# A change to a kernel

A Trainium2 kernel in raw Bass. Each change is traced through the code before it is run; then its result is given, and at the end why.

## The inputs

From the reference program:

~~~python
kernel_name = 'mk_prb_d1_jaxref_r8_d39e0a'
_drawn_inputs = setup_inputs
def setup_inputs(seed: int=0):
    np.random.seed(seed)
    _w = jnp.asarray
    def _L0_attn_setup():
        import jax, jax.numpy as jnp
        import numpy as np
        NUM_BUCKETS = 63
        def _rp_bucket(N):
            rel = jnp.arange(N)[None, :] - jnp.arange(N)[:, None]
            half = NUM_BUCKETS // 2
            return (jnp.clip(rel, -half, half) + half).astype(jnp.int32)
        key = jax.random.key(seed)
        ks = jax.random.split(key, 7)
        B, N, C, H = (4, 128, 128, 16)
        hd = C // H
        g = lambda k, shp, sc: jax.random.normal(k, shp, jnp.float32) * sc
        return {'x': g(ks[0], (B, N, C), 1.0), 'w_qkv': g(ks[1], (3 * C, C), C ** (-0.5)), 'w_proj': g(ks[2], (C, C), C ** (-0.5)), 'b_proj': jnp.zeros((C,), jnp.float32), 'rpe_q_table': g(ks[3], (H, hd, NUM_BUCKETS), 0.02), 'rpe_k_table': g(ks[4], (H, hd, NUM_BUCKETS), 0.02), 'rpe_v_table': g(ks[5], (H, NUM_BUCKETS, hd), 0.02)}
    _L0_attn_in = _L0_attn_setup()
    def _L0_ffn_setup():
        import jax, jax.numpy as jnp
        import numpy as np
        E = 64
        K = 6
        CAP = 64
        ROUTE_SCALE = 1.0
        key = jax.random.key(seed)
        ks = jax.random.split(key, 9)
        B, S, D, I = (2, 128, 128, 88)
        SI = 2 * I
        s = 0.02
        return {'x': jax.random.normal(ks[0], (B, S, D), jnp.float32), 'gate_w': jax.random.normal(ks[1], (E, D), jnp.float32) * s, 'gate_b': jnp.zeros((E,), jnp.float32), 'w1': jax.random.normal(ks[2], (E, I, D), jnp.float32) * s, 'w2': jax.random.normal(ks[3], (E, D, I), jnp.float32) * s, 'w3': jax.random.normal(ks[4], (E, I, D), jnp.float32) * s, 'ws1': jax.random.normal(ks[5], (SI, D), jnp.float32) * s, 'ws2': jax.random.normal(ks[6], (D, SI), jnp.float32) * s, 'ws3': jax.random.normal(ks[7], (SI, D), jnp.float32) * s}
    _L0_ffn_in = _L0_ffn_setup()
    _d = {'L0_attn_x': _L0_attn_in['x'], 'L0_attn_w_qkv': _L0_attn_in['w_qkv'], 'L0_attn_w_proj': _L0_attn_in['w_proj'], 'L0_attn_b_proj': _L0_attn_in['b_proj'], 'L0_attn_rpe_q_table': _L0_attn_in['rpe_q_table'], 'L0_attn_rpe_k_table': _L0_attn_in['rpe_k_table'], 'L0_attn_rpe_v_table': _L0_attn_in['rpe_v_table'], 'L0_ffn_gate_w': _L0_ffn_in['gate_w'], 'L0_ffn_gate_b': _L0_ffn_in['gate_b'], 'L0_ffn_w1': _L0_ffn_in['w1'], 'L0_ffn_w2': _L0_ffn_in['w2'], 'L0_ffn_w3': _L0_ffn_in['w3'], 'L0_ffn_ws1': _L0_ffn_in['ws1'], 'L0_ffn_ws2': _L0_ffn_in['ws2'], 'L0_ffn_ws3': _L0_ffn_in['ws3']}
    _x0 = _d['L0_attn_x']
    _d['L0_attn_x'] = jax.random.normal(jax.random.fold_in(jax.random.key(seed), 1), (4, 1024, 128), dtype=_x0.dtype)
    del _x0
    return _d
def setup_inputs(seed=0):
    import zlib
    import numpy as np
    out = dict(_drawn_inputs(seed))
    spreads = {'L0_attn_b_proj': (0.0, 0.367), 'L0_ffn_gate_b': (0.0, 0.8)}
    factors = {'L0_attn_rpe_q_table': 39.96,
     'L0_attn_rpe_k_table': 64.0,
     'L0_attn_rpe_v_table': 16.493,
     'L0_ffn_gate_w': 8.0,
     'L0_ffn_w1': 8.0,
     'L0_ffn_w2': 8.0,
     'L0_ffn_w3': 8.0,
     'L0_ffn_ws1': 8.0,
     'L0_ffn_ws2': 8.0,
     'L0_ffn_ws3': 8.0}
    for name, (base, spread) in spreads.items():
        noise = np.random.default_rng([zlib.crc32(name.encode()), seed]).standard_normal(out[name].shape)
        drawn = base * np.exp(spread * noise) if base else spread * noise
        out[name] = jnp.asarray(drawn.astype(out[name].dtype))
    for name, factor in factors.items():
        out[name] = (out[name] * factor).astype(out[name].dtype)
    return out
~~~

## The kernel

This version passes the check below. Parts that the changes do not touch are left out, as marked.

~~~python
from contextlib import ExitStack
import concourse.bass as bass
from concourse import mybir
F32 = mybir.dt.float32
BF16 = mybir.dt.bfloat16
I32 = mybir.dt.int32
ALU = mybir.AluOpType
ACT = mybir.ActivationFunctionType
AX = mybir.AxisListType
P = 128
COMBOS = 6
K_PART = [0, 0, 1, 1, 0, 2]
Q_PART = [0, 1, 0, 1, 2, 0]
TILE = 32
WIN = 3 * TILE
SPAN = 6 * TILE
REACH = SPAN + P - 1
VARS = 2
DIST = 4 * TILE - 1
ROW_M = 64
ROW_L = 73
ROW_K = 73
ROWS = 79
FAR = ROWS - ROW_M
LOW = DIST - 1
DROW = 1024 + 128
SLOTS = 16
LAG = 6
RING = 5
BIG = 1.0e30
def wait(eng, sem, value):
    if not isinstance(value, int) or value > 0:
        eng.wait_ge(sem, value)
def span(lo, hi, half):
    lo, hi = max(lo, 512 * half), min(hi, 512 * half + 512)
    return (lo, hi) if lo < hi else None
def value_variant(r):
    return 1 if r <= -2 else 0
def value_kind(variant, s):
    if variant == 0:
        return 0
    if variant == 1:
        return 1
    r = {2: -1, 3: 4}.get(variant, variant - 4)
    return None if abs(s - r) <= 1 else (0 if s < r else 1)
def program(nc, x, wqkvg, w_proj, b_proj, rk_far, rq_far, rk_dist, rq_dist, rv_rows, rv_far,
            gate_b, w13, w2, ws1, ws3, ws2, ident_c, tri_c, kconst_c, vmask_c, slot_c, out):
    B, N, C = x.shape
    T = B * N
    NB = T // P
    G = T // 512
    H = 16
    HD = C // H
    HEADS = B * H
    NJ = N // P
    E = gate_b.shape[1]
    I = w13.shape[3]
    QUADS = E // 4
    assert (T // 512) % 2 == 0 and QUADS % 2 == 0
    SC = float(HD) ** -0.5
    CAP = 64
    hm = 30
    LISTS = 21
    ctx = ExitStack()
    with ctx:
        def sb(name, shape, dt=F32):
            return ctx.enter_context(nc.sbuf_tensor(name, shape, dt))
        def sem(name):
            return ctx.enter_context(nc.semaphore(name))
        def dram(name, shape, dt=F32):
            return nc.dram_tensor(name, shape, dt, kind="Internal").ap()
# ... lines 72 to 81 left out
        acc_d = dram("acc_d", [T + P, C])
        yb_d = dram("yb_d", [E * CAP, C])
        X = sb("X", [P, NB, C])
        XNA = sb("XNA", [P, NB, C])
        VR = sb("VR", [P, B, NJ, H, HD])
        TV = sb("TV", [P, H, VARS, HD])
        PT = sb("PT", [P, TILE + NJ * N + TILE])
# ... lines 89 to 93 left out
        WT = sb("WT", [P, 3, 2 * N])
# ... lines 95 to 99 left out
        WP = sb("WP", [P, NJ, SPAN])
        TOE = sb("TOE", [P, SPAN, HD])
# ... lines 102 to 113 left out
        tiles = E // 2
        tok_i = sb("tok_i", [P, 3, tiles], I32)
        tok_f = sb("tok_f", [P, 4, tiles])
        tcol = sb("tcol", [P, NB])
        KT = sb("KT", [P, CAP + T // 8])
# ... lines 119 to 124 left out
        LG = LGt[:, :].rearrange("p (a e) -> p a e", e=E)
        def cut(t, at, shape, dt=F32):
            n = 1
            for s in shape[1:]:
                n *= s
            w = n if dt == F32 else n // 2
            a = t[:, at:at + w]
            if dt != F32:
                a = a.bitcast(dt)
            names = " ".join("abcd"[:len(shape) - 1])
            kw = {"abcd"[k]: shape[k + 1] for k in range(len(shape) - 1)}
            return (a.rearrange(f"p ({names}) -> p {names}", **kw) if len(shape) > 2 else a), at + w
        at = 0
        QB = NB // 4
# ... lines 139 to 144 left out
        KR, CR = WPf[:, 0:512], WPf[:, 512:N]
        QP0, fz = cut(PT, fz, [P, 3, 512], BF16)
        QP = [QP0]
        KP = [cut(TOEf, 0, [P, 3, 512], BF16)[0]]
        CP = [cut(TOEf, 768, [P, 3, 512], BF16)[0]]
# ... lines 150 to 162 left out
        CT = WTf[:, 2 * N:3 * N].rearrange("p (a n) -> p a n", a=2)
# ... lines 164 to 203 left out
        SETS = len(W13)
        assert 8 * I == 704
        XBT = [TOEf[:, 256 * p:256 * p + 256] for p in range(2)]
        EH = [TOEf[0:I, 512 + 256 * p:768 + 256 * p] for p in range(2)]
        EG = [dq_e[0:I, 256 * p:256 * p + 256] for p in range(2)]
        EY = [dq_s[:, 512 * p:512 * p + 256].rearrange("p (a n) -> p a n", n=P) for p in range(2)]
        Y = XNA
        PS = ctx.enter_context(nc.psum_tensor("PS", [P, 8, 512], F32))
        MISC = PS[:, 6:8, :].rearrange("p a b -> p (a b)")
# ... lines 213 to 234 left out
        rows_out, y_in, acc_added, acc_in = sem("rows_out"), [sem(f"y_in{n}") for n in range(4)], sem("acc_added"), sem("acc_in")
# ... lines 236 to 238 left out
        s1_ready, s1_read, s2_ready, s2_read = (
            sem("s1_ready"), sem("s1_read"), sem("s2_ready"), sem("s2_read"))
# ... lines 241 to 245 left out
        win_in, toe_in, toe_out = [sem("win_in0"), sem("win_in1")], sem("toe_in"), sem("toe_out")
        y_psum, ym_ready = sem("y_psum"), sem("ym_ready")
        v_ready, pv_done, o_copied, fin_psum, on_ready = (
            sem("v_ready"), sem("pv_done"), sem("o_copied"), sem("fin_psum"), sem("on_ready"))
        ex_T, ex_Tc, ex_h, ex_silu, ex_g, ex_y, ex_yc, ex_out = (
            sem("ex_T"), sem("ex_Tc"), sem("ex_h"),
            sem("ex_silu"), sem("ex_g"), sem("ex_y"), sem("ex_yc"), [sem("ex_out0"), sem("ex_out1")])
# ... lines 253 to 259 left out
        def live(h, c):
            return c is None or 0 <= h < HEADS
        def iterations(eng, body):
            for h in range(-4, hm):
                body(0, h, True)
            yield
            for h in range(hm, HEADS + 2):
                body(0, h, True)
        def routing(h):
            q, j = divmod(h + 3, 6)
            return (q, j) if 0 <= q < 4 else (None, None)
        def after(g, count, n=1):
            return not isinstance(g, int) or g + n < count
        def projected(h, s):
            early = G * (HEADS - H) // HEADS
            return {(HEADS, 10): range(0, early // 2), (HEADS + 1, 0): range(early // 2, early),
                    (None, None): range(early, G)}.get((h, s), ())
        def load_w13(eng, e):
            k = e % SETS
            eng.dma_start(W13[k].rearrange("p (j a) w i -> p j (a w i)", j=2),
                          w13.rearrange("p (j m) w i -> p j m (w i)", j=2)[:, :, 2 * e:2 * e + 2, :].rearrange("p j a n -> p j (a n)")
                          ).then_inc(w13_in[k], 16)
        def load_w2(eng, e):
            k = e % SETS
            eng.dma_start(W2[k][0:I, :, :].rearrange("p (j a) c -> p j (a c)", j=2),
                          w2.rearrange("i (j m) c -> i j m c", j=2)[:, :, 2 * e:2 * e + 2, :].rearrange("i j a c -> i j (a c)")
                          ).then_inc(w2_in[k], 16)
        def batch_of(h):
            b = h // H
            return b if isinstance(h, int) else nc.s_assert_within(
                b, 0, B - 1, skip_runtime_bounds_check_because="the loops' heads are below HEADS")
        def rows(t, offset, pattern):
            return bass.AP(t.tensor, offset, pattern)
        QUERIES = 16 * 4
        KEYS = 16 * 3
        STORES = 16 * (3 + 3 + 4)
        ZEROS = 16 * 3
        ACC_ZEROS = 16 * ((T + P) // (2 * (C + E)))
        ROWS_OUT = 16 * (G + 4)
        block = ctx.enter_context(nc.Block())
        @block.sync
        def _(sp):
            def parts_out(dst, src, part, sem_):
                for n in range(0, COMBOS, 2):
                    a, b = part[n], part[n + 1]
                    s = src[:, a:a + 1, :].ap
                    view = bass.AP(src.tensor, src[:, a:a + 1, :].offset,
                                   [list(s[0]), [(b - a) * src.ap[1][0], 2], list(s[-1])])
                    sp.dma_start(dst[:, n:n + 2, :], view).then_inc(sem_, 16)
            xv = x.rearrange("b (j p) c -> p (b j) c", p=P)
            for g in range(4):
                n = NB // 4
                sp.dma_start(X[:, n * g:n * g + n, :], xv[:, n * g:n * g + n, :]).then_inc(x_in, 16)
            for dst, src in ((tres[:, 0, :], rk_dist), (tres[:, 1, :], rq_dist), (ident[:, :], ident_c)):
                sp.dma_start(dst, src).then_inc(tabs_in, 16)
            for dst, src in ((wq_s, wqkvg), (ws1_s, ws1), (ws3_s, ws3), (wp[:, :], w_proj),
                             (cqk[:, 0, :], rk_far), (cqk[:, 1, :], rq_far)):
                sp.dma_start(dst, src).then_inc(w_in, 16)
            sp.dma_start(ws2_s[0:I], ws2.rearrange("c i d -> i c d")).then_inc(w_in, 16)
            sp.dma_start(rvr_s, rv_rows.rearrange("m h d -> m (h d)")).then_inc(w_in, 16)
            sp.dma_start(rev_s, rows(ident_c, 3, [[1, P], [1, P]])).then_inc(w_in, 16)
            sp.dma_start(bp_s, b_proj.partition_broadcast(P)).then_inc(w_in, 16)
            sp.dma_start(gb_s, gate_b.partition_broadcast(P)).then_inc(w_in, 16)
# ... lines 323 to 329 left out
            edge = (REACH - DIST) // 2
            for lo, n, src in ((0, edge, Z[0:edge, 0:C]), (edge, DIST, Ym[0:DIST, 0:C]), (edge + DIST, edge, Ym[0:edge, C:2 * C])):
                sp.dma_start(toe_d[:, lo:lo + n, :].rearrange("h m d -> m h d"),
                             src.rearrange("p (h d) -> p h d", h=H)).then_inc(toe_out, 16)
            sp.dma_start(dq_d[:, 0:N], Z[:, :]).then_inc(zeros_out, 16)
            sp.dma_start(dq_d[:, N:DROW], Z[:, 0:P]).then_inc(zeros_out, 16)
            sp.dma_start(zero_d, Z[0:3, 0:N // 2].bitcast(BF16)).then_inc(zeros_out, 16)
            def stores(g, p, k2):
                tok = bass.ds(g * 512, 512)
                sp.wait_ge(q_cut, g + 1)
                parts_out(q_stack[:, :, tok], QP[p], Q_PART, stacks_out[p])
                sp.wait_ge(k_cut, g + 1)
                parts_out(k_stack[:, :, tok], KP[p], K_PART, stacks_out[p])
                sp.wait_ge(c_cut, g + 1)
                for m in range(2):
                    sp.dma_start(q_far[:, 3 * m:3 * m + 3, tok], CP[p][16 * m:16 * m + 16, :, :]).then_inc(stacks_out[p], 16)
                    sp.dma_start(k_far[:, 3 * m:3 * m + 3, tok], CP[p][32 + 16 * m:48 + 16 * m, :, :]).then_inc(stacks_out[p], 16)
# ... lines 347 to 352 left out
            sp.wait_ge(toe_out, 48)
            sp.wait_ge(pads_set, 2)
            sp.wait_ge(psum_zeroed, 1)
            def load_queries(h):
                r, b, hh = h % RING, h // H, h % H
                tok = slice(b * N, b * N + N)
                sp.dma_start(Qs[0:48, r, :], q_stack[hh * HD:hh * HD + HD, :, tok].rearrange("d n t -> (d n) t")).then_inc(stack_in[r], 16)
                sp.dma_start(tab[0:48, r, :, :],
                             tab_stack[hh * HD:hh * HD + HD, :, :, :].rearrange("d n v p -> (d n) v p")).then_inc(stack_in[r], 16)
                sp.dma_start(Qs[ROW_M:ROW_M + 3, r, :], zero_d).then_inc(stack_in[r], 16)
                sp.dma_start(Qs[ROW_M + 6:ROW_M + 12, r, :], q_far[hh, :, tok]).then_inc(stack_in[r], 16)
            def load_keys(h):
                r, b, hh = h % RING, h // H, h % H
                tok = slice(b * N, b * N + N)
                sp.dma_start(Ks[0:48, r, :], k_stack[hh * HD:hh * HD + HD, :, tok].rearrange("d n t -> (d n) t")).then_inc(keys_in[r], 16)
                for m, row in ((0, ROW_M + 3), (1, ROW_M + 12)):
                    sp.dma_start(Ks[row:row + 3, r, :], k_far[hh, 3 * m:3 * m + 3, tok]).then_inc(keys_in[r], 16)
            def load_results(n):
                sp.dma_start(Y[:, 8 * n:8 * n + 8, :], yb_d[n * 1024:(n + 1) * 1024, :].rearrange("(a p) c -> p a c", p=P)).then_inc(y_in[n], 16)
            def shear(p, part):
                return rows(aj_d, (3 * p + part) * P * N + TILE - 1, [[N - 1, TILE], [TILE * N, 4], [1, N]])
            def window_in(h, part):
                sp.wait_ge(s2_read, SLOTS * h + 8 * part + 8)
                if part == 0:
                    wait(sp, y_psum, h)
                base = PT[:, 4 * part * (N + P):4 * part * (N + P) + SPAN]
                src = rows(base, base.offset, [list(base.ap[0]), [N + P, 4], [1, SPAN]])
                sp.dma_start(WP[:, 4 * part:4 * part + 4, :], src).then_inc(win_in[part], 16)
            def iteration(i, c, peeled):
                h = 4 * i + c
                on = lambda n: (not peeled) or 0 <= c + n < HEADS
                if on(-1):
                    window_in(h - 1, 0)
                    own = toe_d[bass.ds((h - 1) % H, 1), 0:SPAN, :].rearrange("a v d -> a (v d)")
                    sp.dma_start(TOE[:, :, :].rearrange("p a b -> p (a b)"),
                                 rows(own, own.offset, [[HD, P], [1, SPAN * HD]])).then_inc(toe_in, 16)
                if on(3):
                    sp.wait_ge(dq_out, 16 * (h + 4))
                    wait(sp, aj_parts, 2 * h + 6)
                    sp.dma_start(dq_s[:, :], rows(dq_d, 1, [[DROW + 1, P], [1, N]])).then_inc(dq_in, 16)
                if on(0):
                    sp.wait_ge(mparts_ready, h + 1)
                    for n in range(3):
                        sp.dma_start(Qs[ROW_M + n:ROW_M + n + 1, h % RING, :].rearrange("p (c j) -> p c j", j=TILE),
                                     mparts[:, n, :]).then_inc(mrow_in, 16)
                if on(4):
                    wait(sp, s2_ready, SLOTS * h)
                    load_queries(h + 4)
                if on(-1):
                    window_in(h - 1, 1)
                if on(2):
                    t = h + 2
                    sp.wait_ge(aj_out, 16 * (t + 1))
                    wait(sp, s2_ready, SLOTS * h)
                    for part in range(3):
                        sp.dma_start(WTb[TILE * part:TILE * part + TILE, t % 3, :, :, :].rearrange("p s j n -> p s (j n)"),
                                     shear(t % 2, part)).then_inc(wt_in[t % 3], 16)
                if on(4):
                    load_keys(h + 4)
                if h - hm in (3, 9, 15):
                    load_results((h - hm + 3) // 6)
                if 0 <= h < (T + P) // (2 * (C + E)):
                    n = 2 * (C + E)
                    sp.wait_ge(exb_zeroed, 1)
                    sp.dma_start(acc_d.rearrange("(p a) c -> p (a c)", p=P)[:, n * h:n * h + n],
                                 exb[:, :, :].rearrange("p a c -> p (a c)")).then_inc(acc_zeroed, 16)
                if 0 <= h < G:
                    sp.dma_start(xn_d[h * 512:(h + 1) * 512, 0:C].rearrange("(a p) c -> p a c", p=P),
                                 XNA[:, 4 * h:4 * h + 4, :]).then_inc(rows_out, 16)
                if 0 <= h + 2 < 24 and (h + 2) % 6 == 0:
                    q = (h + 2) // 6
# ... lines 424 to 426 left out
                if on(3):
# ... lines 428 to 431 left out
                    sp.dma_start(aj_d[t % 2].rearrange("n p x -> p n x"), ajp[:, :, :, :].rearrange("p n j d -> p n (j d)")).then_inc(aj_out, 16)
                if 0 <= h - (hm - SETS + 1) < SETS - 1:
                    e = h - (hm - SETS + 1)
                    sp.wait_ge(rows_out, ROWS_OUT)
                    sp.wait_ge(tabs_out, 96)
# ... lines 437 to 444 left out
            next(steps)
            sp.wait_ge(y_psum, hm - 1)
            load_w13(sp, SETS - 1)
            load_w2(sp, SETS - 1)
            for e in range(QUADS):
                if e + SETS < QUADS:
                    sp.wait_ge(ex_h, e + 1)
                    load_w13(sp, e + SETS)
                    sp.wait_ge(ex_y, e + 1)
                    load_w2(sp, e + SETS)
                sp.wait_ge(ex_yc, e + 1)
                sp.dma_start(yb_d[e * 4 * CAP:(e + 1) * 4 * CAP, :].rearrange("(a p) c -> p a c", p=P), EY[e % 2]
                             ).then_inc(ex_out[e % 2], 16)
            for p in range(2):
                sp.wait_ge(ex_out[p], 16 * (QUADS // 2))
            load_results(0)
            for _ in steps:
                pass
            for r in range(RING):
                sp.wait_ge(stack_in[r], QUERIES * len(range(r, HEADS, RING)))
                sp.wait_ge(keys_in[r], KEYS * len(range(r, HEADS, RING)))
            sp.wait_ge(dq_out, 16 * HEADS)
            ov = out.rearrange("b (j p) c -> p (b j) c", p=P)
            for g in range(G):
# ... lines 469 to 472 left out
        def _(pool):
# ... lines 474 to 485 left out
            def group(g, p, k2):
                def gstep(ins, k):
                    ins.then_inc(cut_step, 1)
                    pool.wait_ge(cut_step, g * 4 + k)
                pool.wait_ge(kf_ready, g + 1)
                gstep(pool.tensor_tensor(KR, KF, KP[p][:, 0, :], ALU.subtract), 1)
                gstep(pool.tensor_tensor(KP[p][:, 1, :], KR, zero_row, ALU.add), 2)
                gstep(pool.tensor_tensor(KR, KR, KP[p][:, 1, :], ALU.subtract), 3)
                pool.tensor_tensor(KP[p][:, 2, :], KR, zero_row, ALU.add).then_inc(k_cut, 1)
                pool.wait_ge(c_half, g + 1)
                gstep(pool.tensor_tensor(CR[0:64, :], CR[0:64, :], CP[p][0:64, 1, :], ALU.subtract), 4)
                pool.tensor_tensor(CP[p][0:64, 2, :], CR[0:64, :], zero_row[0:64, :], ALU.add).then_inc(c_cut, 1)
            for g in range(G):
                group(g, g % 2, g // 2)
            def dispatch(e):
                k = e % SETS
                for a in range(2):
                    n = 2 * e + a
                    pool.indirect_dma_start(
                        out=XB[k][:, a, :], out_offset=None, in_=xn_d,
                        in_offset=bass.IndirectOffsetOnAxis(ap=tok_i[:, 0, n:n + 1], axis=0),
                        bounds_check=T - 1, oob_is_err=False,
                    ).then_inc(xb_in[k], 16)
            def combine(n):
                pool.wait_ge(y_in[n // 8], 16)
                for half in range(2):
                    wait(pool, acc_added, 16 * (2 * n + half))
                    pool.indirect_dma_start(
                        out=acc_d, out_offset=bass.IndirectOffsetOnAxis(ap=tok_i[:, 1 + half, n:n + 1], axis=0),
                        in_=Y[:, n, :], in_offset=None, bounds_check=T + P - 1, oob_is_err=True, compute_op=ALU.add,
                    ).then_inc(acc_added, 16)
            def iteration(i, c, peeled):
                h = 4 * i + c
                if 0 <= h + 3 < HEADS:
                    wait(pool, aj_out, 16 * (h + 3))
                    for part in range(2):
                        low = ajp[:, 1:3, 4 * part:4 * part + 4, 0:DIST]
                        r1 = dq_s[:, 512 * part:512 * part + 512].rearrange("p (a n) -> p a n", n=P)[:, :, 0:DIST]
                        pool.wait_ge(aj_copied, 2 * h + 7 + part)
                        pool.tensor_copy(low[:, 0], r1).then_inc(aj_mid, 1)
                        pool.wait_ge(aj_mid, 2 * h + 7 + part)
                        pool.tensor_tensor(low[:, 1], r1, low[:, 0], ALU.subtract).then_inc(aj_parts, 1)
                if 0 <= h - (hm - SETS + 1) < SETS - 1:
                    pool.wait_ge(tok_ready, 1)
                    pool.wait_ge(rows_out, ROWS_OUT)
                    pool.wait_ge(acc_zeroed, ACC_ZEROS)
                    dispatch(h - (hm - SETS + 1))
                m = h - hm
                if 0 <= m < tiles:
                    combine(m)
                if m == tiles:
                    pool.wait_ge(acc_added, 32 * tiles)
                    for n in range(4):
                        pool.dma_start(Y[:, 8 * n:8 * n + 8, :],
                                       acc_d[n * 1024:(n + 1) * 1024, :].rearrange("(a p) c -> p a c", p=P)).then_inc(acc_in, 16)
                if m == tiles + 1:
                    pool.wait_ge(acc_in, 64)
                    for g in range(G):
                        pool.tensor_tensor(X[:, 4 * g:4 * g + 4, :], X[:, 4 * g:4 * g + 4, :], Y[:, 4 * g:4 * g + 4, :],
                                           ALU.add).then_inc(y_added, 1)
            steps = iterations(pool, iteration)
            next(steps)
            pool.wait_ge(y_psum, hm - 1)
            dispatch(SETS - 1)
            for e in range(QUADS - SETS):
                pool.wait_ge(ex_yc, e + 1)
                dispatch(e + SETS)
            for _ in steps:
                pass
        @block.tensor
        def _(pe):
            def mm(o, l, r, start=True, stop=True):
                return pe.matmul(o, l, r, start=start, stop=stop, skip_group_check=True)
            pe.sem_inc(fin_psum, 1)
            pe.wait_ge(tabs_in, 48)
            def transposes(g):
                pe.wait_ge(xn_ready, g + 1)
                wait(pe, z_added, g - 1)
                for q in range(4):
                    ins = pe.transpose(PS[:, 0, q * P:(q + 1) * P], XNA[:, 4 * g + q, :], ident[:, :])
                ins.then_inc(xt_psum, 1)
            def shared_out(g):
                pe.wait_ge(sh_ready, 2 * g + 2)
                for q in range(4):
                    for a in range(2):
                        ins = mm(PS[:, 0, q * P:(q + 1) * P], HG[0:I, a, q * P:(q + 1) * P], ws2_s[0:I, a, :],
                                 start=q == 0 and a == 0, stop=a == 1)
                ins.then_inc(z_psum, 1)
            def group(g, p, k2):
# ... lines 575 to 608 left out
            def keys_by_expert(q):
                pe.wait_ge(key_ready, q + 1)
                for a in range(4):
                    ins = pe.transpose(PS[:, 7, a * P:(a + 1) * P], RB[:, 2 * a:2 * a + 2, :].rearrange("p a e -> p (a e)"), ident[:, :])
                ins.then_inc(key_psum, 1)
            def lists_by_slot():
                pe.wait_ge(lists_ready, 1)
                for k in range(2):
                    ins = mm(PS[CAP * k:CAP * k + CAP, 7, 0:tiles], slots[tiles * k:tiles * k + tiles, :],
                             ident[tiles * k:tiles * k + tiles, tiles * k:tiles * k + tiles])
                ins.then_inc(lists_psum, 1)
            def bias(bank, half, J, r):
                ins = None
                for s in range(4):
                    t = 4 * J + s
                    w = span(TILE * (t - 1), TILE * (t + 2), half)
                    w = w and (max(w[0], 0), min(w[1], N))
                    if w and w[0] < w[1]:
                        a = w[0] - TILE * (t - 1)
                        ins = mm(PS[TILE * s:TILE * s + TILE, bank, w[0] - 512 * half:w[1] - 512 * half],
                                 eye3[0:WIN, :], WTb[0:WIN, r, s, J, a:a + w[1] - w[0]], start=False)
                return ins
            def scores(bank, half, J, r, r3):
                pieces = []
                for s in range(4):
# ... lines 634 to 651 left out
            def unit(i, c, u, which):
                h, r = c, c % RING
                ready, read, bank = ((s1_ready, s1_read, 0), (s2_ready, s2_read, 2))[which]
                if which == 0 and u == 0:
                    pe.wait_ge(stack_in[r], QUERIES * (h // RING + 1))
                    pe.wait_ge(keys_in[r], KEYS * (h // RING + 1))
                    pe.wait_ge(wt_in[h % 3], 48 * (h // 3 + 1))
                if which == 1 and u == 0:
                    pe.wait_ge(mrow_in, 48 * (h + 1))
                wait(pe, read, SLOTS * h + u - 1)
                J, half = u // 2, u % 2
                scores(bank + u % 2, half, J, r, h % 3).then_inc(ready, 1)
            def values(i, c, J):
                h, p = 4 * i + c, c % 2
                pe.wait_ge(s2_read, SLOTS * h + 2 * J + 2)
                if J == 0:
                    pe.wait_ge(v_ready, h + 1)
# ... lines 669 to 679 left out
                PTJ = PT[:, TILE + N * J:TILE + N * J + N].rearrange("p (t q x) -> p t q x", q=4, x=TILE)
# ... lines 681 to 688 left out
            def near(h):
                for b, k in [(8 + 8 * q + a, 0) for a in range(8) for q in range(4)] + [(b, -1) for b in range(8)] + [(b, 1) for b in range(40, 48)]:
                    to = (b - 8) % 32
                    q, a = to // 8, to % 8
                    J0, J1 = max(0, -k), min(NJ, NJ - k)
                    ins = mm(PS[TILE * q:TILE * q + TILE, 6, 32 * a + 4 * (J0 + k):32 * a + 4 * (J1 + k)],
                             TOE[:, SPAN - 4 * b - 4:SPAN - 4 * b, :].rearrange("p a b -> p (a b)"), WP[:, J0:J1, 4 * b:4 * b + 4],
                             start=k == 0 and a == 0)
                ins.then_inc(y_psum, 1)
            def misc_free(h, *which):
                for s, v, *per in which:
                    most = HEADS
                    wait(pe, s, (per[0] if per else 1) * (v if not isinstance(v, int) else min(v, most)))
            def project(groups, heads):
                def columns_of(g):
                    wait(pe, pj_Tc, g - 1)
                    for q in range(4):
                        ins = pe.transpose(PS[:, g % 2, q * P:(q + 1) * P], VR[:, g // 2, 2 * q + g % 2, :, :].rearrange("p h d -> p (h d)"), ident[:, :])
                    ins.then_inc(pj_T, 1)
                pe.wait_ge(on_ready, heads)
                pe.wait_ge(s2_read, SLOTS * HEADS)
                columns_of(groups[0])
                for g in groups:
                    if g + 1 in groups:
                        columns_of(g + 1)
                    pe.wait_ge(pj_Tc, g + 1)
                    wait(pe, pj_add, g - 1)
                    for q in range(4):
                        ins = mm(PS[:, 2 + g % 2, q * P:(q + 1) * P], CT[:, g % 2, q * P:(q + 1) * P], wp[:, :], start=q == 0)
                    ins.then_inc(pj_y, 1)
            def iteration(i, c, peeled):
                h = 4 * i + c
                on = lambda n: (not peeled) or 0 <= c + n < HEADS
                q_r, j_r = routing(h)
                for s in range(SLOTS):
# ... lines 724 to 727 left out
                    if projected(h if peeled else -1, s):
                        project(projected(h, s), HEADS - H)
                    if on(1):
                        unit(i, c + 1, s, 0)
# ... lines 732 to 744 left out
                    if s < LAG and on(-1):
                        unit(i, c - 1, s + SLOTS - LAG, 1)
                    if s == 9 and on(-2):
                        misc_free(h, (aj_copied, h + 4, 2), (top_read, h + 1))
# ... lines 749 to 752 left out
                    if s == 5 and on(3):
                        r = (h + 3) % RING
                        misc_free(h, (top_read, h + 1), (dq_copied, h + 4))
                        pe.wait_ge(dq_in, 16 * (h + 4))
                        pe.wait_ge(keys_in[r], KEYS * ((h + 3) // RING + 1))
                        for part in range(2):
                            bank = 6 + part
                            for a in range(4):
                                J = 4 * part + a
                                pe.matmul(PS[:, bank, a * P:a * P + DIST], dq_s[0:DIST, J * P:(J + 1) * P],
                                          ident[0:DIST, 0:DIST], start=a == 0, stop=False, is_transpose=True,
                                          skip_group_check=True)
                            for a in range(4):
                                J = 4 * part + a
                                ins = mm(PS[:, bank, a * P:a * P + DIST], Ks[:, r, J * P:(J + 1) * P], tab[:, r, 1, 0:DIST],
                                         start=False)
                            ins.then_inc(aj_psum, 1)
                    if s == 13 and on(-1):
                        misc_free(h, (top_read, h + 1), (on_ready, h - 1), (aj_copied, h + 4, 2), (dq_copied, h + 5))
                        pe.wait_ge(toe_in, 16 * h)
                        for part in range(2):
                            pe.wait_ge(win_in[part], 16 * h)
                        near(h - 1)
                    if s == 13 and j_r == 1:
                        misc_free(h, (dq_copied, h + 5))
                        keys_by_expert(q_r)
                    if s == 13 and h == LISTS:
                        misc_free(h, (dq_copied, h + 5))
                        lists_by_slot()
                    if s == 15 and on(-1):
                        pe.wait_ge(ym_ready, h)
                        for q in range(4):
                            ins = mm(PS[TILE * q:TILE * q + HD, 4 + (c - 1) % 2, 0:256], ysel[:, q, :], Ym[:, :], start=False)
                        ins.then_inc(rel_done, 1)
                    if s % 2 and s >= LAG + 3 and on(0):
                        values(i, c, (s - LAG - 3) // 2)
                    if s % 2 and s < LAG + 3 and on(-1):
                        values(i, c - 1, (s - LAG - 3 + SLOTS) // 2)
            steps = iterations(pe, iteration)
            next(steps)
            pe.wait_ge(dq_copied, hm + 4)
            pe.wait_ge(s1_read, SLOTS * (hm + 1))
            pe.wait_ge(s2_read, SLOTS * hm - LAG)
            def columns_of_four(e):
                p, k = e % 2, e % SETS
                pe.wait_ge(xb_in[k], 32 * (e // SETS + 1))
                wait(pe, ex_Tc, e - 1)
                for a in range(2):
                    ins = pe.transpose(PS[:, p, a * P:(a + 1) * P], XB[k][:, a, 0:C], ident[:, :])
                ins.then_inc(ex_T, 1)
            def hidden(e):
                p, k = e % 2, e % SETS
                pe.wait_ge(w13_in[k], 16 * (e // SETS + 1))
                pe.wait_ge(ex_Tc, e + 1)
                wait(pe, ex_g, e - 1)
                for m in range(4):
                    for w in range(2):
                        half, a = m // 2, m % 2
                        at = a * P + half * CAP
                        ins = mm(PS[0:I, 2 + p, (4 * w + m) * CAP:(4 * w + m + 1) * CAP], W13[k][:, m, w, :],
                                 XBT[p][:, at:at + CAP], start=m == 0 and w == 0)
                ins.then_inc(ex_h, 1)
            columns_of_four(0)
            hidden(0)
            columns_of_four(1)
            for e in range(QUADS):
                p, k = e % 2, e % SETS
                if e + 1 < QUADS:
                    hidden(e + 1)
                if e + 2 < QUADS:
                    columns_of_four(e + 2)
                pe.wait_ge(ex_g, e + 1)
                pe.wait_ge(w2_in[k], 16 * (e // SETS + 1))
                wait(pe, ex_yc, e - 1)
                for m in range(4):
                    half, a = m // 2, m % 2
                    ins = mm(PS[CAP * half:CAP * half + CAP, 6 + p, a * C:(a + 1) * C], EG[p][:, m * CAP:(m + 1) * CAP],
                             W2[k][0:I, m, :], start=a == 0)
                ins.then_inc(ex_y, 1)
            pe.wait_ge(ex_yc, QUADS)
            for _ in steps:
                pass
            project(projected(None, None), HEADS)
        @block.scalar
        def _(act):
            act.wait_ge(stats_ready, 1)
            act.activation(rstd, rstd, ACT.Sqrt).then_inc(rstd_ready, 1)
            def columns(g, p):
                act.wait_ge(xt_psum, g + 1)
                wait(act, sh_psum, 2 * g - 2)
                act.activation(XT[:, p, :], PS[:, 0, :], ACT.Copy).then_inc(xt_ready, 1)
# ... lines 844 to 866 left out
                group(g, g % 2, g // 2)
            def route_exps(q):
                act.wait_ge(route_max, q + 1)
                act.activation(RB[:, :, :].rearrange("p a e -> p (a e)"), RB[:, :, :].rearrange("p a e -> p (a e)"),
                               ACT.Exp).then_inc(route_exp, 1)
            def keys_out(q):
                act.wait_ge(key_psum, q + 1)
                wait(act, list_of, q)
                act.activation(KT[:, CAP:CAP + 512], PS[:, 7, :], ACT.Copy).then_inc(key_read, 1)
            def halves_together():
                act.wait_ge(halves_ready, 1)
                for k in range(2):
                    act.activation(KT[0:E, CAP * k:CAP * k + CAP], lists[E * k:E * k + E, :], ACT.Copy).then_inc(halves_in, 1)
            def exps(i, c, u):
                h = 4 * i + c
                act.wait_ge(s2_ready, SLOTS * h + u + 1)
                J, half = u // 2, u % 2
                if isinstance(h, int) and h == 0 and u == 0:
                    act.wait_ge(pt_free, 1)
                if half == 0:
                    wait(act, pv_done, NJ * (h - 1) + J + 1)
                    wait(act, win_in[J // 4], 16 * h)
                act.activation(PT[:, TILE + N * J + 512 * half:TILE + N * J + 512 * half + 512],
                               PS[:, 2 + u % 2, :], ACT.Exp).then_inc(s2_read, 1)
            def project(groups):
                for g in groups:
                    act.wait_ge(pj_T, g + 1)
                    wait(act, pj_y, g - 1)
                    act.activation(CT[:, g % 2, :].rearrange("p (t q x) -> p q t x", q=4, x=TILE),
                                   PS[:, g % 2, :].rearrange("p (q t x) -> p q t x", q=4, x=TILE), ACT.Copy).then_inc(pj_Tc, 1)
            def iteration(i, c, peeled):
                h = 4 * i + c
                on = lambda n: (not peeled) or 0 <= c + n < HEADS
                for s in range(SLOTS):
                    if projected(h if peeled else -1, s):
                        project(projected(h, s))
                    if s == 11 and on(4):
                        act.wait_ge(dq_psum, h + 5)
                        wait(act, dq_out, 16 * (h + 4))
                        act.activation(dq_e[:, :], MISC, ACT.Copy).then_inc(dq_copied, 1)
                    if s in (5, 6) and on(3):
                        part = s - 5
                        act.wait_ge(aj_psum, 2 * h + 7 + part)
                        wait(act, aj_out, 16 * (h + 3))
                        act.activation(ajp[:, 0, 4 * part:4 * part + 4, 0:DIST],
                                       PS[:, 6 + part, :].rearrange("p (a n) -> p a n", n=P)[:, :, 0:DIST],
                                       ACT.Copy).then_inc(aj_high, 1)
                    if s == 7 and routing(h)[1] == 0:
                        route_exps(routing(h)[0])
                    if s == 7 and h == LISTS:
                        halves_together()
                    if s == 14 and routing(h)[1] == 1:
                        keys_out(routing(h)[0])
                    if s >= LAG and on(0):
                        exps(i, c, s - LAG)
                    if s < LAG and on(-1):
                        exps(i, c - 1, s + SLOTS - LAG)
                    if s == 4 and on(-2):
                        act.wait_ge(rel_done, h - 1)
                        act.wait_ge(fin_psum, h - 1)
                        act.activation(Oev[:, c % 2, :], PS[:, 4 + c % 2, 0:256], ACT.Copy).then_inc(o_copied, 1)
            steps = iterations(act, iteration)
            next(steps)
            act.wait_ge(y_psum, hm - 1)
            act.wait_ge(dq_out, 16 * (hm + 4))
            def copy_columns(e, p):
                act.wait_ge(ex_T, e + 1)
                wait(act, ex_h, e - 1)
                act.activation(XBT[p], PS[:, p, 0:256], ACT.Copy).then_inc(ex_Tc, 1)
            def silu(e, p):
                act.wait_ge(ex_h, e + 1)
                wait(act, ex_g, e - 1)
                act.activation(EH[p], PS[0:I, 2 + p, 0:256], ACT.Silu).then_inc(ex_silu, 1)
            act.wait_ge(aj_out, 16 * (hm + 3))
            copy_columns(0, 0)
            silu(0, 0)
            copy_columns(1, 1)
            for e in range(QUADS):
                if e + 1 < QUADS:
                    silu(e + 1, (e + 1) % 2)
                if e + 2 < QUADS:
                    copy_columns(e + 2, e % 2)
            for p in range(2):
                act.wait_ge(ex_out[p], 16 * (QUADS // 2))
            for _ in steps:
                pass
            project(projected(None, None))
        @block.vector
        def _(dve):
            n = [0]
            def step(ins):
                n[0] += 1
                ins.then_inc(dve_step, 1)
                dve.wait_ge(dve_step, n[0])
# ... lines 961 to 978 left out
            def rows_of(g):
                for q in range(4):
                    ins = dve.tensor_scalar(XNA[:, 4 * g + q, :], X[:, bass.ds(g * 4 + q, 1), :].rearrange("p a c -> p (a c)"),
                                            mean[:, bass.ds(g * 4 + q, 1)], rstd[:, bass.ds(g * 4 + q, 1)],
                                            ALU.subtract, ALU.mult)
                ins.then_inc(xn_ready, 1)
            def shared_add(g):
                dve.wait_ge(z_psum, g + 1)
                dve.tensor_tensor(X[:, bass.ds(g * 4, 4), :], X[:, bass.ds(g * 4, 4), :],
                                  PS[:, 0, :].rearrange("p (q c) -> p q c", q=4), ALU.add).then_inc(z_added, 1)
            PER = 4
            def far_half(g, p, gstep):
                dve.wait_ge(cf_ready, g + 1)
                gstep(dve.tensor_tensor(CR[0:64, :], CF[0:64, :], CP[p][0:64, 0, :], ALU.subtract))
                dve.tensor_copy(CP[p][0:64, 1, :], CR[0:64, :]).then_inc(c_half, 1)
            def group(g, p, k2):
                k = [0]
                def gstep(ins):
                    k[0] += 1
                    ins.then_inc(dve_step, 1)
                    dve.wait_ge(dve_step, g * PER + (base + k[0]))
                if after(g, G):
                    rows_of(g + 1)
# ... lines 1002 to 1034 left out
            step(dve.tensor_tensor(cqk[:, :, H:2 * H], cqk[:, :, H:2 * H], cqk[:, :, 0:H], ALU.subtract))
            dve.tensor_scalar(cqk[:, 1, :], cqk[:, 1, :], SC, None, ALU.mult).then_inc(cqk_scaled, 1)
            dve.wait_ge(tv_psum, 1)
            step(dve.tensor_copy(TV[:, :, :, :].rearrange("p h v d -> p v h d"),
# ... lines 1039 to 1062 left out
            def over_e(a):
                return a.unsqueeze(2).broadcast_to([P, QB, E])
# ... lines 1065 to 1102 left out
            def merge(rounds):
                dve.wait_ge(halves_in, 2)
                both = KT[0:E, 0:2 * CAP]
                for r in rounds:
                    first = slots[:, 8 * r:8 * r + 8]
                    step(dve.max(first, both))
                    if r < 7:
                        step(dve.match_replace(both, first, both, -1.0))
                    else:
                        dve.sem_inc(lists_ready, 1)
            def tokens():
                key, tok, empty, dump = (tok_f[:, k, :] for k in range(4))
                dve.wait_ge(lists_psum, 1)
                dve.tensor_copy(key, PS[:, 7, 0:tiles]).then_inc(tok_read, 1)
                dve.wait_ge(tok_read, 1)
                step(dve.tensor_scalar(tok, key, -1.0, float(T), ALU.mult, ALU.add))
# ... lines 1119 to 1131 left out
            def project(groups):
                dve.wait_ge(y_added, G)
                for g in groups:
                    dve.wait_ge(pj_y, g + 1)
                    dve.tensor_tensor(X[:, g * 4:g * 4 + 4, :], X[:, g * 4:g * 4 + 4, :],
                                      PS[:, 2 + g % 2, :].rearrange("p (a c) -> p a c", a=4), ALU.add).then_inc(pj_add, 1)
            dve.sem_inc(psum_zeroed, 1)
            def iteration(i, c, peeled):
                h = 4 * i + c
                on = lambda m: (not peeled) or 0 <= c + m < HEADS
                for s in range(SLOTS):
                    if projected(h if peeled else -1, s):
                        project(projected(h, s))
                    if s == 0 and on(0):
                        dve.wait_ge(s1_read, SLOTS * h + SLOTS)
                        wait(dve, top_psum, h)
                        dve.tensor_reduce(top[:, :], tops[:, h % 2, :, :].rearrange("p j c -> p c j"), AX.X, ALU.max).then_inc(top_ready, 1)
                    if on(1):
                        dve.wait_ge(s1_ready, SLOTS * (h + 1) + s + 1)
                        dve.tensor_reduce(tops[:, (h + 1) % 2, s // 2, 16 * (s % 2):16 * (s % 2) + 16],
                                          PS[:, s % 2, :].rearrange("p (c i) -> p c i", i=TILE), AX.X, ALU.max,
                                          apply_transpose=True).then_inc(s1_read, 1)
                    if s == 1 and on(0):
                        def hstep(ins, m):
                            ins.then_inc(max_step, 1)
                            dve.wait_ge(max_step, 4 * h + m)
                        dve.wait_ge(top_psum, h + 1)
                        wait(dve, mrow_in, 48 * h)
                        dve.tensor_reduce(mx[:, 0, :], PS[0:TILE, 6, 0:P].rearrange("p (g j) -> p j g", g=4), AX.X, ALU.max,
                                          negate=True).then_inc(top_read, 1)
                        dve.wait_ge(top_read, h + 1)
                        hstep(dve.tensor_copy(mparts[:, 0, :], mx[:, 0, :]), 1)
# ... lines 1164 to 1167 left out
                    if s == 4 and on(0):
# ... lines 1169 to 1171 left out
                        dve.tensor_tensor(Vst[:, c % 2, :, :, 0:HD], v.unsqueeze(2).broadcast_to([P, NJ, VARS, HD]),
                                          t.unsqueeze(1).broadcast_to([P, NJ, VARS, HD]), ALU.add).then_inc(v_ready, 1)
                    if s == 9 and on(-2):
                        hh = h - 2
# ... lines 1176 to 1189 left out
                    if s == 13 and on(-1):
                        dve.wait_ge(y_psum, h)
                        wait(dve, rel_done, h - 1)
                        dve.tensor_tensor(Ym[:, :].rearrange("p (t a x) -> p a t x", t=NJ, x=4),
# ... lines 1194 to 1203 left out
                if c == -1:
# ... lines 1205 to 1208 left out
                    dve.memset(PT[:, 0:TILE], 0.0)
                    dve.memset(PT[:, TILE + NJ * N:], 0.0).then_inc(pt_free, 1)
            steps = iterations(dve, iteration)
            next(steps)
            dve.wait_ge(dq_out, 16 * (hm + 4))
            def silu(e, p, k):
                dve.wait_ge(ex_silu, e + 1)
                wait(dve, ex_y, e - 1)
                dve.tensor_tensor(EG[p], PS[0:I, 2 + p, 256:512], EH[p], ALU.mult).then_inc(ex_g, 1)
            def weighted(e):
                p, k = e % 2, e % SETS
                dve.wait_ge(ex_y, e + 1)
                wait(dve, ex_out[p], 16 * (e // 2))
                for a in range(2):
                    for half in range(2):
                        at = slice(CAP * half, CAP * half + CAP)
                        n = C + 2 * e + a + tiles * half
                        ins = dve.tensor_scalar(EY[p][at, a, :], PS[at, 6 + p, a * C:(a + 1) * C], XB[k][at, a, n:n + 1], None, ALU.mult)
                ins.then_inc(ex_yc, 1)
            dve.wait_ge(aj_out, 16 * (hm + 3))
            silu(0, 0, 0)
            for e in range(QUADS):
# ... lines 1231 to 1233 left out
            for p in range(2):
                dve.wait_ge(ex_out[p], 16 * (QUADS // 2))
            for _ in steps:
                pass
            project(projected(None, None))
def kernel(**inputs):
# ... lines 1240 to 1243 left out
    H, HD, NBK = a["attn_rpe_q_table"].shape
    C = H * HD
    E, D = a["ffn_gate_w"].shape
    I = a["ffn_w1"].shape[1]
    f32 = np.float32
    def by_distance(table, sign):
        return table[..., np.clip(sign * (np.arange(P) - (DIST // 2)), -31, 31) + 31]
    def rows_by_distance(table, sign):
        return by_distance(table, sign).reshape(C, P)
    def far(table, lower, upper):
        t = np.zeros((H, HD, 2, H), f32)
        for h in range(H):
            t[h, :, 0, h] = table[h, :, lower]
            t[h, :, 1, h] = table[h, :, upper]
        return t.reshape(C, 2 * H)
# ... lines 1259 to 1295 left out
    for name, v in arrays.items():
        v = np.ascontiguousarray(v)
        feed[f"in_{name}"] = v
        args.append(nc.dram_tensor(f"in_{name}", v.shape, mybir.dt.from_np(v.dtype), kind="ExternalInput").ap())
    out = nc.dram_tensor("out_0", a["attn_x"].shape, F32, kind="ExternalOutput").ap()
# ... lines 1301 to 1304 left out
~~~

## The check

Each version is built for the chip and then run in the instruction-level simulator with its race detector on. The run must end, and the outputs must be finite and agree with the reference within bounds. A version can fail by a data race, a semaphore race, a deadlock, NaN or inf, wrong values, a read of memory that it has not written, or a refusal by the build. The simulator fills memory that was never written with NaN and refuses most reads of bytes that still belong to an earlier tile.

## Change 1, to the kernel above

~~~diff
--- before.py
+++ after.py
@@ -371,18 +371,11 @@
                 sp.dma_start(Y[:, 8 * n:8 * n + 8, :], yb_d[n * 1024:(n + 1) * 1024, :].rearrange("(a p) c -> p a c", p=P)).then_inc(y_in[n], 16)
             def shear(p, part):
                 return rows(aj_d, (3 * p + part) * P * N + TILE - 1, [[N - 1, TILE], [TILE * N, 4], [1, N]])
-            def window_in(h, part):
-                sp.wait_ge(s2_read, SLOTS * h + 8 * part + 8)
-                if part == 0:
-                    wait(sp, y_psum, h)
-                base = PT[:, 4 * part * (N + P):4 * part * (N + P) + SPAN]
-                src = rows(base, base.offset, [list(base.ap[0]), [N + P, 4], [1, SPAN]])
-                sp.dma_start(WP[:, 4 * part:4 * part + 4, :], src).then_inc(win_in[part], 16)
             def iteration(i, c, peeled):
                 h = 4 * i + c
                 on = lambda n: (not peeled) or 0 <= c + n < HEADS
                 if on(-1):
-                    window_in(h - 1, 0)
+                    wait(sp, y_psum, h - 1)
                     own = toe_d[bass.ds((h - 1) % H, 1), 0:SPAN, :].rearrange("a v d -> a (v d)")
                     sp.dma_start(TOE[:, :, :].rearrange("p a b -> p (a b)"),
                                  rows(own, own.offset, [[HD, P], [1, SPAN * HD]])).then_inc(toe_in, 16)
@@ -398,8 +391,6 @@
                 if on(4):
                     wait(sp, s2_ready, SLOTS * h)
                     load_queries(h + 4)
-                if on(-1):
-                    window_in(h - 1, 1)
                 if on(2):
                     t = h + 2
                     sp.wait_ge(aj_out, 16 * (t + 1))
@@ -506,16 +497,28 @@
                         in_offset=bass.IndirectOffsetOnAxis(ap=tok_i[:, 0, n:n + 1], axis=0),
                         bounds_check=T - 1, oob_is_err=False,
                     ).then_inc(xb_in[k], 16)
-            def combine(n):
+            def combine(n, half):
                 pool.wait_ge(y_in[n // 8], 16)
-                for half in range(2):
-                    wait(pool, acc_added, 16 * (2 * n + half))
-                    pool.indirect_dma_start(
-                        out=acc_d, out_offset=bass.IndirectOffsetOnAxis(ap=tok_i[:, 1 + half, n:n + 1], axis=0),
-                        in_=Y[:, n, :], in_offset=None, bounds_check=T + P - 1, oob_is_err=True, compute_op=ALU.add,
-                    ).then_inc(acc_added, 16)
+                wait(pool, acc_added, 16 * (2 * n + half))
+                pool.indirect_dma_start(
+                    out=acc_d, out_offset=bass.IndirectOffsetOnAxis(ap=tok_i[:, 1 + half, n:n + 1], axis=0),
+                    in_=Y[:, n, :], in_offset=None, bounds_check=T + P - 1, oob_is_err=True, compute_op=ALU.add,
+                ).then_inc(acc_added, 16)
+            def window(h, part):
+                pool.wait_ge(s2_read, SLOTS * h + 8 * part + 8)
+                if part == 0:
+                    wait(pool, y_psum, h)
+                base = PT[:, 4 * part * (N + P):4 * part * (N + P) + SPAN]
+                src = rows(base, base.offset, [list(base.ap[0]), [N + P, 4], [1, SPAN]])
+                pool.tensor_copy(WP[:, 4 * part:4 * part + 4, :], src).then_inc(win_in[part], 1)
             def iteration(i, c, peeled):
                 h = 4 * i + c
+                if 0 <= h - 1 < HEADS:
+                    window(h - 1, 0)
+                if 0 <= h - 1 - hm < tiles:
+                    combine(h - 1 - hm, 1)
+                if 0 <= h - 1 < HEADS:
+                    window(h - 1, 1)
                 if 0 <= h + 3 < HEADS:
                     wait(pool, aj_out, 16 * (h + 3))
                     for part in range(2):
@@ -532,7 +535,7 @@
                     dispatch(h - (hm - SETS + 1))
                 m = h - hm
                 if 0 <= m < tiles:
-                    combine(m)
+                    combine(m, 0)
                 if m == tiles:
                     pool.wait_ge(acc_added, 32 * tiles)
                     for n in range(4):
@@ -550,6 +553,7 @@
             for e in range(QUADS - SETS):
                 pool.wait_ge(ex_yc, e + 1)
                 dispatch(e + SETS)
+            pool.wait_ge(ex_yc, QUADS)
             for _ in steps:
                 pass
         @block.tensor
@@ -771,7 +775,7 @@
                         misc_free(h, (top_read, h + 1), (on_ready, h - 1), (aj_copied, h + 4, 2), (dq_copied, h + 5))
                         pe.wait_ge(toe_in, 16 * h)
                         for part in range(2):
-                            pe.wait_ge(win_in[part], 16 * h)
+                            pe.wait_ge(win_in[part], h)
                         near(h - 1)
                     if s == 13 and j_r == 1:
                         misc_free(h, (dq_copied, h + 5))
@@ -885,7 +889,7 @@
                     act.wait_ge(pt_free, 1)
                 if half == 0:
                     wait(act, pv_done, NJ * (h - 1) + J + 1)
-                    wait(act, win_in[J // 4], 16 * h)
+                    wait(act, win_in[J // 4], h)
                 act.activation(PT[:, TILE + N * J + 512 * half:TILE + N * J + 512 * half + 512],
                                PS[:, 2 + u % 2, :], ACT.Exp).then_inc(s2_read, 1)
             def project(groups):
~~~

### Trace

1. The hunks in order.
 - Sync: `window_in` is deleted. Its first call becomes `wait(sp, y_psum, h - 1)`, ahead of the TOE load.
 - Sync: `window_in(h - 1, 1)`, between the query load and the WT load, is gone, and its `s2_read` wait with it.
 - Pool: `combine(n)` becomes `combine(n, half)`. New `window(h, part)` copies PT to WP and increments `win_in[part]` by 1.
 - Pool iteration: window 0, the second half of the previous combine, window 1, then the old body with `combine(m, 0)`.
 - Pool: `pool.wait_ge(ex_yc, QUADS)` before the loop resumes.
 - Tensor and scalar: the `win_in` waits go from `16 * h` to `h`.

2. Operand legality. PT and WP are SBUF tensors, F32 by default. The source is `[list(base.ap[0]), [N + P, 4], [1, SPAN]]`, so the partition step stays in dim 0 and the later steps are element steps. Part 1 begins at 4*1152 = 4608; row J=7 covers 8064 to 8256, and PT is 32+8192+32 = 8256 wide. The destination `WP[:, 4*part:4*part+4, :]` is [P,4,192], the same count. GpSimd touches no PSUM here. In bounds and legal.

3. Are the PT bytes written when the window reads them? Window (h,0) reads inside rows J=0..3 (row 3: 3456 to 3648, inside 3104 to 4128) plus the left pad. It waits for `s2_read >= 16h+8`, which is eight half rows, J=0..3 both halves. Part 1 waits for 16h+16 and also reads the right pad. The pads come from the vector memsets with `pt_free`, which the scalar engine awaits before its first Exp into PT; `s2_read` carries that order to Pool.

4. Can the scalar engine overwrite PT before Pool has read it? `exps` for head h waits `win_in[J // 4] >= h`. Pool adds 1 per head and part: head 1 needs 1, head 30 needs 30, head 63 needs 63. A single engine increments each semaphore, so a count of h means windows 0 to h-1. The tensor engine before `near(h - 1)` waits for h on both parts, windows 0 to h-1 again. No factor of 16 remains on any printed wait.

5. Is WP free when Pool writes it? `window(h-1, 0)` waits `y_psum >= h-1`, so `near(0..h-2)` has completed. Part 1 follows on the same queue, after that wait. At h=1 the wait is zero, but KR and CR alias `WPf` in the prologue. Their last printed users are Pool and vector operations; the scores that lead to `s2_read >= 8` come after `c_cut`, the stack stores and the loads. That chain covers Pool's own old writes too.

6. Does the expert phase use WP? Where W13, W2 and XB lie is in left-out lines. Suppose the last set lies in WP. `load_w13(sp, SETS - 1)` and `dispatch(SETS - 1)` both wait `y_psum >= hm - 1 = 29`, meaning `near(28)` is done; `near(28)` in turn waited for window 28. On resumption Pool writes window 29 only after `ex_yc >= 16`. The last vector `weighted` reads XB itself and follows `ex_y`, which ends the W2 reads, and those follow `hidden`. Every weight and token buffer has been consumed by then. EY, which a DMA still reads, is in `dq_s`, not WP. The new wait closes this. PT still holds the rows J=0..3 of head 29 throughout, since only `s2_read >= 474` is reached.

7. What did the removed sync waits protect?
 - TOE: `y_psum >= h-1` is kept, so `near(h-2)` is done. The first load, at h=1, follows sync's iteration 0, which awaited `mparts_ready`, `aj_out` and `dq_out`; of the prologue users of TOE (KP, CP), the compute ones are past, their cuts having been awaited in `stores`, and the stores that read them signal `stacks_out`, whose wait is in left-out lines.
 - TOE after the experts: sync still waits for both `ex_out` before resuming.
 - Qs, tab and Ks of head h+4 share slot (h-1)%5 and wait `s2_ready >= 16h`, all score units of head h-1.
 - WTb slot (h+2)%3 = (h-1)%3 waits for the same count.
 - `dq_s` waits `aj_parts >= 2h+6`, which Pool gives after its last read for head h+2.
 - The aj store into `aj_d[t % 2]` overwrites what the shear of head h+1 read. Its own waits are left out; still, `s2_ready >= 16h` comes after head h+1's first unit, which awaited `wt_in`. `s2_read` added nothing there that `s2_ready` does not give.

8. Can Pool's new position close a cycle? Pool iteration h first needs `s2_read >= 16(h-1)+8` and `y_psum >= h-1`, both from iteration h-1 of the other engines. Window 1 needs `s2_read >= 16h`, given by the scalar engine at s=5 of iteration h. Before that point the scalar engine needs `aj_psum >= 2h+7`; the tensor engine gives it after `dq_in`, which sync issues after `aj_parts >= 2h+6`, Pool's work of iteration h-1. At s=4 it needs `rel_done >= h-1`, which goes back to `near(h-2)` and window h-2, in Pool iteration h-1 before its aj work. At s=6 `exps` of head h needs window (h-1,0), already allowed. So each dependency goes backwards.

9. Dispatch now stands in front of later windows. `tok_ready` comes from vector lines that are left out. `ACC_ZEROS` has (4096+128)/384 = 11 stores, at h=0..10. `rows_out` has eight stores at h=0..7 and four more whose printed condition gives h=-2, 4, 10, 16. `tok_ready` is unseen; lists are made at 21 and dispatch begins at hm-SETS+1. The exact iteration cannot be settled from the printed lines, and nothing printed shows it late.

10. Combine. h=30: `combine(0,0)`, waiting 0. h=31: `combine(0,1)` waits 16, then `combine(1,0)` waits 32. h=45: `combine(14,1)` waits 464, `combine(15,0)` waits 480. h=62: m = tiles = 32, `combine(31,1)` waits 1008 first, and then the wait is 1024 = 32*32. One accumulate is in flight at a time. `y_in[1]` is needed at m=8 and loaded at m=3; n=2 at 9 for 16; n=3 at 15 for 24. Pool's reload of Y follows all source reads.

11. The tail. At h=63 Pool does windows 62, then waits `acc_in >= 64` and makes `y_added`. At h=64 the windows of head 63 need `s2_read` of 1008+8 and 1024, which the scalar engine gives by s=5 of iteration 64, ahead of its `project` at s=10. The vector `project` there needs `y_added`, from Pool iteration 63. `near(63)` at s=13 needs `win_in` of 64 each, 64 windows per part. The counts agree and no wait points forward.

12. Same-queue neighbours. The Trainium skill warns, on the GPSIMD page, that consecutive Pool instructions do not synchronise the Q7 cores. The two copies write disjoint halves of WP and read PT, each on its own partitions; the following aj copies touch ajp and `dq_s`. No added instruction reads a preceding Pool output.

13. Weighing. The riskiest new access is window 29 into WP after the experts; `pool.wait_ge(ex_yc, QUADS)` closes it. The overwrite of PT is closed by `wait(act, win_in[J // 4], h)`. What remains is the unseen time of `tok_ready` and the unseen aliases. The forecast is that the run ends with correct values.

Verdict before the run: it passes the check (chance of passing: 87 in 100).

### Result

The version passed the check. It also gave the right result on a Trainium2 chip.

## Why change 1 passed

A near version failed with a data race:

~~~text
RaceCondition: Single-core race (core 0)
WRITE(WP) without proper synchronization with prior op READ(WP) which is DVE instruction #1410, but this WRITE is only synchronized with DVE instructions through #1409.
Prior Instruction I-40139 : DVE TensorScalarPtr wait:S[ex_out0]>=112 out=[dt.float32@dq_s_set:[[1024, 64], [1, 128]]] in=[dt.float32@PS_set+3072:[[4096, 64], [1, 128]], dt.float32@WP_set+668:[[1536, 64], [1, 1]]] op0=AluOpType.mult reverse0=False op1=AluOpType.bypass reverse1=False apply_transpose=False is_tensor_scalar_addr=False is_scalar_tensor_tensor=False is_tensor_tensor_scan=False negate_second_output=False 
[cut]
~~~

From that version to this one:

~~~diff
--- before.py
+++ after.py
@@ -554,5 +554,5 @@
                 pool.wait_ge(ex_yc, e + 1)
                 dispatch(e + SETS)
-            pool.wait_ge(ex_y, QUADS)
+            pool.wait_ge(ex_yc, QUADS)
             for _ in steps:
                 pass
~~~

`window(29, 0)`, Pool's first write to WP after the expert phase, was the easiest place to break. Its own waits already hold when Pool resumes: it needs `s2_read` 16*29 + 8 = 472, and 474 is reached before the experts; it needs `y_psum` 29, which Pool awaited before `dispatch(SETS - 1)`. Only the line before the loop resumes holds it back.

The near version had `pool.wait_ge(ex_y, QUADS)` there. `ex_y` counts the tensor engine's output matmuls. Quad 15's matmul waits `ex_yc` >= 14, so only `weighted(0)` to `weighted(13)` must have ended. The message names a vector read of WP with `S[ex_out0]>=112`: 16 * (e // 2) = 112 with p = 0 gives e = 14. That is the `XB[k][at, a, n:n + 1]` operand of `weighted(14)`; the message does not print the writer's instruction. The likely writer is Pool's `tensor_copy` into WP.

`ex_yc` is incremented on the last vector instruction of `weighted`, so 16 puts every such read before the copy. The rule comes from the code and the message: a buffer is free of its readers for the engine that writes it next when that engine has waited, directly or through other engines, for the completion of all of them. Elsewhere the `win_in` waits of h match one increment per head and part.

The trace in hindsight. The forecast was right. Step 6 decided it: it supposed that the last set lies in WP, found that `weighted` reads XB itself after `ex_y`, and closed the place with the wait on `ex_yc`. That alias stood in left-out lines and was a supposition; the near version's message, which reads `WP_set`, confirms that the XB of quad 14's set lies in WP, and SETS, which would tell whether that is the last set, is not printed. Step 9 left the time of `tok_ready` open; the run ended, so it does not block Pool. Steps 5 and 7 rested partly on left-out prologue and store lines, and the race detector reported nothing there.

To carry over. When a copy moves to another engine and writes a buffer that a different phase borrows, find that phase's last reader and wait on that reader's own completion semaphore, not on the semaphore of the matmul that feeds it.
